# A change to a kernel

A Trainium2 kernel in Tile. Each change is traced through the code before it is run; then its result is given, and at the end why.

## The inputs

From the reference program:

~~~python
kernel_name = 'mk_macaron_d1_jaxref_r4_d3e0fe'
_drawn_inputs = setup_inputs
def setup_inputs(seed: int=0):
    np.random.seed(seed)
    _w = jnp.asarray
    def _L0_attn_setup():
        import jax, jax.numpy as jnp
        import numpy as np
        B_SZ, T, D_IN, H = (8, 256, 256, 256)
        key = jax.random.key(seed)
        ks = jax.random.split(key, 9)
        lim_u = 1.0 / np.sqrt(D_IN)
        return {'x': jax.random.normal(ks[0], (B_SZ, T, D_IN), dtype=jnp.float32), 'W_u': jax.random.uniform(ks[1], (H, D_IN), jnp.float32, -lim_u, lim_u), 'b_u': jax.random.uniform(ks[2], (H,), jnp.float32, -lim_u, lim_u), 'W_g': jax.random.uniform(ks[3], (H, D_IN), jnp.float32, -lim_u, lim_u), 'b_g': jax.random.uniform(ks[4], (H,), jnp.float32, -lim_u, lim_u), 'A': jnp.eye(H, dtype=jnp.float32) * 0.6, 'Bm': jax.random.normal(ks[5], (H, H), dtype=jnp.float32), 'Cm': jax.random.normal(ks[6], (H, H), dtype=jnp.float32), 'D': jax.random.normal(ks[7], (H,), dtype=jnp.float32)}
    _L0_attn_in = _L0_attn_setup()
    def _L0_ffn_setup():
        import math
        import jax, jax.numpy as jnp
        from jax import lax
        import numpy as np
        E = 16
        K = 2
        CF = 1.25
        key = jax.random.key(seed)
        k0, k1, k2, k3, k4 = jax.random.split(key, 5)
        B, S, D, H = (2, 512, 256, 256)
        scale = 0.02
        return {'x': jax.random.normal(k0, (B, S, D), dtype=jnp.float32), 'router_w': jax.random.normal(k1, (D, E), dtype=jnp.float32) * scale, 'gate_w': jax.random.normal(k2, (E, D, H), dtype=jnp.float32) * scale, 'up_w': jax.random.normal(k3, (E, D, H), dtype=jnp.float32) * scale, 'down_w': jax.random.normal(k4, (E, H, D), dtype=jnp.float32) * scale}
    _L0_ffn_in = _L0_ffn_setup()
    _d = {'L0_attn_x': _L0_attn_in['x'], 'L0_attn_W_u': _L0_attn_in['W_u'], 'L0_attn_b_u': _L0_attn_in['b_u'], 'L0_attn_W_g': _L0_attn_in['W_g'], 'L0_attn_b_g': _L0_attn_in['b_g'], 'L0_attn_A': _L0_attn_in['A'], 'L0_attn_Bm': _L0_attn_in['Bm'], 'L0_attn_Cm': _L0_attn_in['Cm'], 'L0_attn_D': _L0_attn_in['D'], 'L0_ffn_router_w': _L0_ffn_in['router_w'], 'L0_ffn_gate_w': _L0_ffn_in['gate_w'], 'L0_ffn_up_w': _L0_ffn_in['up_w'], 'L0_ffn_down_w': _L0_ffn_in['down_w']}
    _x0 = _d['L0_attn_x']
    _d['L0_attn_x'] = jax.random.normal(jax.random.fold_in(jax.random.key(seed), 1), (4, 2048, 256), dtype=_x0.dtype)
    del _x0
    return _d
def setup_inputs(seed=0):
    import zlib
    import numpy as np
    out = dict(_drawn_inputs(seed))
    spreads = {}
    factors = {'L0_attn_b_g': 3.414,
     'L0_attn_D': 3.651,
     'L0_ffn_router_w': 8.0,
     'L0_ffn_gate_w': 8.0,
     'L0_ffn_up_w': 8.0,
     'L0_ffn_down_w': 8.0}
    for name, (base, spread) in spreads.items():
        noise = np.random.default_rng([zlib.crc32(name.encode()), seed]).standard_normal(out[name].shape)
        drawn = base * np.exp(spread * noise) if base else spread * noise
        out[name] = jnp.asarray(drawn.astype(out[name].dtype))
    for name, factor in factors.items():
        out[name] = (out[name] * factor).astype(out[name].dtype)
    return out
~~~

## The kernel

This version passes the check below.

~~~python
from contextlib import ExitStack, nullcontext
import concourse.bass as bass
import concourse.tile as tile
from concourse import mybir
from concourse._compat import with_exitstack
from concourse.masks import make_identity, make_upper_triangular
F32 = mybir.dt.float32
I32 = mybir.dt.int32
AF = mybir.ActivationFunctionType
ALU = mybir.AluOpType
AX = mybir.AxisListType
PSUM = bass.MemoryType.PSUM
DRAM = bass.MemoryType.DRAM
P = 128
D = 256
KC = D // P
E = 16
K = 2
NTOK = 8192
GT = 8
NG = NTOK // (GT * P)
NT = NTOK // P
CAPACITY = 1280
REGION = NTOK + P
NB = (NTOK * K + E * (P - 1)) // P
PER_GROUP = GT * K
EPS = 1e-5
C_TOK, C_EXP, C_W = D, D + 1, D + 3
ROW = D + 8
BATCH = 4
T = NTOK // BATCH
L = 32
NC = T // L
NS = BATCH * NC
SUB = 512
def over_last(ap, n):
    return ap.unsqueeze(len(ap.shape)).to_broadcast([*ap.shape, n])
def over_first(ap, n):
    return ap.unsqueeze(1).to_broadcast([ap.shape[0], n, *ap.shape[1:]])
def window(g):
    first = max(0, PER_GROUP * g - (E - 1))
    return first, (NB if g == NG else PER_GROUP * (g + 1) - (E - 1))
def only_after(tc, group, ins, after):
    for a in after:
        tc.add_manual_dep(
            ins,
            a.name,
            mybir.DependencyInfo(mybir.DependencyClass.Sync, mybir.DependencyReason.DATA),
            reason="rows in common",
        )
    tc.declare_no_dep(ins, group=group, keep=list(after), reason="no rows in common")
    tc.add_to_no_dep_group(group, ins)
@with_exitstack
def macaron_kernel(ctx: ExitStack, tc: tile.TileContext, t: dict, out: bass.AP):
    nc = tc.nc
    const = ctx.enter_context(tc.tile_pool(name="const", bufs=1))
    dram = ctx.enter_context(tc.tile_pool(name="dram", bufs=1, space=DRAM))
    def by_group(rows):
        return rows.rearrange("(g j p) d -> g p j d", j=GT, p=P)
    x_in = by_group(t["x"].flatten_outer_dims())
    mid = dram.tile([NTOK + P, D], F32, name="mid")
    ident = const.tile([P, P], F32, name="ident")
    make_identity(nc, ident)
    before = const.tile([P, P], F32, name="before")
    make_upper_triangular(nc, before, val=1.0, diag=False)
    ones = const.tile([P, P], F32, name="ones")
    nc.vector.memset(ones, 1.0)
    rev = const.tile([P, E], F32, name="rev")
    padio = const.tile([P, E], F32, name="padio")
    blk = const.tile([P, NB + 1], F32, name="blk")
    spare = const.tile([P, 1], I32, name="spare")
    dummy = const.tile([P, 1], I32, name="dummy")
    tri = const.tile([P, E, E], F32, name="tri")
    nc.gpsimd.iota(spare, pattern=[[0, 1]], base=NTOK, channel_multiplier=1)
    nc.gpsimd.iota(dummy, pattern=[[0, 1]], base=E * REGION, channel_multiplier=1)
    tok = const.tile([P, NT], I32, name="tok")
    nc.gpsimd.iota(tok, pattern=[[P, NT]], base=0, channel_multiplier=1)
    with tc.tile_pool(name="count", bufs=1) as cp:
        for dst, step, base, by_p in ((rev, -1, E, 0), (padio, REGION, 0, 1), (blk, 1, 0, 0)):
            i = cp.tile(list(dst.shape), I32, name="i")
            nc.gpsimd.iota(i, pattern=[[step, dst.shape[1]]], base=base, channel_multiplier=by_p)
            nc.vector.tensor_copy(dst, i)
        up = cp.tile([P, E], F32, name="up")
        nc.vector.tensor_scalar(up, rev, -1.0, float(E), ALU.mult, ALU.add)
        nc.vector.tensor_tensor(tri, over_first(up, E), over_last(up, E), ALU.is_le)
    pad = const.tile([P, ROW], F32, name="pad")
    nc.vector.memset(pad, 0.0)
    nc.vector.memset(pad[:, C_EXP : C_EXP + K], -1.0)
    nc.vector.tensor_copy(pad[:, C_TOK : C_TOK + 1].bitcast(I32), spare)
    rw = const.tile([P, KC, E], F32, name="rw")
    nc.scalar.dma_start(rw, t["router_w"].rearrange("(k p) e -> p k e", p=P))
    def load_experts(pool):
        w_gu = pool.tile([P, E, KC, 2, D], F32, name="w_gu")
        w_dn = pool.tile([P, E, KC, D], F32, name="w_dn")
        for e in range(0, E, 4):
            s = slice(e, e + 4)
            for n, w in enumerate(("gate_w", "up_w")):
                nc.scalar.dma_start(
                    w_gu[:, s, :, n, :].rearrange("p e k h -> p (e k) h"),
                    t[w][s].rearrange("e (k p) h -> p (e k) h", p=P),
                )
            nc.scalar.dma_start(
                w_dn[:, s].rearrange("p e k h -> p (e k) h"),
                t["down_w"][s].rearrange("e (k p) h -> p (e k) h", p=P),
            )
        return w_gu, w_dn
    def norm_stats(pool, xt):
        mv = pool.tile([P, GT, 2], F32, name="mv")
        for j in range(GT):
            st = pool.tile([P, nc.vector.BN_STATS_DIM], F32, name="st")
            nc.vector.bn_stats(st, xt[:, j, :])
            nc.vector.bn_aggr(mv[:, j, :], st)
        ve = pool.tile([P, GT], F32, name="ve")
        nc.vector.tensor_scalar_add(ve, mv[:, :, 1], EPS)
        r = pool.tile([P, GT], F32, name="r")
        ri = r.bitcast(I32)
        nc.vector.tensor_single_scalar(ri, ve.bitcast(I32), 1, ALU.logical_shift_right)
        nc.vector.tensor_scalar(ri, ri, -1.0, float(0x5F3759DF), ALU.mult, ALU.add)
        for _ in range(3):
            q = pool.tile([P, GT], F32, name="q")
            nc.vector.scalar_tensor_tensor(q, r, -0.5, r, ALU.mult, ALU.mult)
            nc.vector.tensor_tensor(q, q, ve, ALU.mult)
            rn = pool.tile([P, GT], F32, name="rn")
            nc.vector.scalar_tensor_tensor(rn, q, 1.5, r, ALU.add, ALU.mult)
            r = rn
        return mv, r
    def normalize(dst, src, mv, r, j):
        nc.vector.tensor_scalar(dst, src, mv[:, j, 0:1], r[:, j : j + 1], ALU.subtract, ALU.mult)
    class Half:
        def __init__(self, f, acc):
            self.f, self.acc = f, acc
            self.x_disp = dram.tile([E * REGION + P, ROW], F32, name=f"x_disp{f}")
            self.scatters = [[] for _ in range(NG + 1)]
            self.sums = []
            self.inits = []
            self.stack = ExitStack()
            enter = self.stack.enter_context
            self.sm = enter(tc.tile_pool(name=f"fsm{f}", bufs=2))
            self.xn = enter(tc.tile_pool(name=f"fxn{f}", bufs=2))
            self.xt = enter(tc.tile_pool(name=f"fxt{f}", bufs=3))
            self.one = enter(tc.tile_pool(name=f"fone{f}", bufs=1))
            self.ps_t = enter(tc.tile_pool(name=f"fpt{f}", bufs=3, space=PSUM))
            self.ps_r = enter(tc.tile_pool(name=f"fpr{f}", bufs=1, space=PSUM))
            self.ps = self.xep = self.wp = None
            self.fe = self.one.tile([P, NB + 1], F32, name="fe")
            self.fr = self.one.tile([P, NB + 1], F32, name="fr")
            nc.vector.memset(self.fe, 0.0)
            nc.vector.memset(self.fr, 0.0)
            self.full = self.one.tile([P, E], F32, name="full0")
            nc.vector.memset(self.full, 0.0)
            self.cum = None
            self.n = None
            self.loads, self.products = [], []
            self.nb = 0
            self.scatter(dummy, pad, 0)
        def scatter(self, idx, src, g):
            i = nc.gpsimd.indirect_dma_start(
                out=self.x_disp[:, :],
                out_offset=bass.IndirectOffsetOnAxis(ap=idx, axis=0),
                in_=src,
                in_offset=None,
            ).ins
            only_after(tc, f"rows{self.f}", i, [])
            self.scatters[g].append(i)
        def group(self, g, xt):
            sm = self.sm
            mv, r = norm_stats(sm, xt)
            xn = self.xn.tile([P, GT, ROW], F32, name="xn")
            lg = self.ps_r.tile([P, GT, E], F32, name="lg")
            nc.vector.memset(xn[:, :, C_W + K :], 0.0)
            nc.vector.tensor_copy(
                xn[:, :, C_TOK].bitcast(I32), tok[:, g * GT : (g + 1) * GT]
            )
            for j in range(GT):
                normalize(xn[:, j, 0:D], xt[:, j, :], mv, r, j)
                pt = self.ps_t.tile([P, KC, P], F32, name="pt")
                for k in range(KC):
                    nc.tensor.transpose(pt[:, k, :], xn[:, j, k * P : (k + 1) * P], ident)
                xj = self.xt.tile([P, KC, P], F32, name="xt")
                nc.scalar.copy(xj, pt)
                for k in range(KC):
                    nc.tensor.matmul(
                        lg[:, j, :], lhsT=xj[:, k, :], rhs=rw[:, k, :], start=k == 0, stop=k == KC - 1
                    )
            top = sm.tile([P, GT, K], F32, name="top")
            sel = sm.tile([P, GT, K], F32, name="sel")
            oh = sm.tile([P, GT, K, E], F32, name="oh")
            rest = lg
            for k in range(K):
                nc.vector.tensor_reduce(top[:, :, k], rest, AX.X, ALU.max)
                eq = sm.tile([P, GT, E], F32, name="eq")
                nc.vector.tensor_tensor(eq, rest, over_last(top[:, :, k], E), ALU.is_equal)
                nc.vector.tensor_tensor(eq, eq, over_first(rev, GT), ALU.mult)
                nc.vector.tensor_reduce(sel[:, :, k], eq, AX.X, ALU.max)
                nc.vector.tensor_tensor(
                    oh[:, :, k, :], over_first(rev, GT), over_last(sel[:, :, k], E), ALU.is_equal
                )
                if k < K - 1:
                    rest = sm.tile([P, GT, E], F32, name="rest")
                    nc.vector.scalar_tensor_tensor(
                        rest, oh[:, :, k, :], -1e30, lg, ALU.mult, ALU.add
                    )
            p = sm.tile([P, GT, E], F32, name="p")
            nc.vector.tensor_tensor(p, lg, over_last(top[:, :, 0], E), ALU.subtract)
            nc.scalar.activation(p, p, AF.Exp)
            rs = sm.tile([P, GT], F32, name="rs")
            nc.vector.tensor_reduce(rs, p, AX.X, ALU.add)
            nc.vector.reciprocal(rs, rs)
            pk = sm.tile([P, GT, K], F32, name="pk")
            nc.vector.tensor_tensor(pk, top, over_last(top[:, :, 0], K), ALU.subtract)
            nc.scalar.activation(pk, pk, AF.Exp)
            nc.vector.scalar_tensor_tensor(pk, pk, 0.5, over_last(rs, K), ALU.mult, ALU.mult)
            cum = sm.tile([P, GT + 1, K * E], F32, name="cum")
            if g == 0:
                nc.vector.memset(cum[:, 0, :], 0.0)
            else:
                nc.vector.tensor_copy(cum[:, 0, :], self.cum[:, GT, :])
            ohf = oh.rearrange("p j k e -> p j (k e)")
            for j in range(GT):
                nc.vector.tensor_tensor(cum[:, j + 1, :], cum[:, j, :], ohf[:, j, :], ALU.add)
            self.cum = cum
            pr = self.ps_r.tile([P, GT, K, E], F32, name="pr")
            prf = pr.rearrange("p j k e -> p (j k e)")
            nc.tensor.matmul(
                prf, lhsT=before, rhs=ohf.rearrange("p j s -> p (j s)"), start=True, stop=False
            )
            nc.tensor.matmul(
                prf,
                lhsT=ones,
                rhs=cum[:, 0:GT, :].rearrange("p j s -> p (j s)"),
                start=False,
                stop=True,
            )
            rk = sm.tile([P, GT, K, E], F32, name="rk")
            nc.scalar.copy(rk, pr)
            both = sm.tile([P, GT, E], F32, name="both")
            nc.vector.tensor_tensor(both, rk[:, :, 0, :], rk[:, :, 1, :], ALU.add)
            m = sm.tile([P, GT, K, E], F32, name="m")
            for k in range(K):
                nc.vector.tensor_tensor(m[:, :, k, :], oh[:, :, k, :], both, ALU.mult)
            pos = sm.tile([P, GT, K], F32, name="pos")
            nc.vector.tensor_reduce(pos, m, AX.X, ALU.add)
            nc.vector.tensor_tensor(rk, rk, oh, ALU.mult)
            mine = sm.tile([P, GT, K], F32, name="mine")
            nc.vector.tensor_reduce(mine, rk, AX.X, ALU.add)
            nc.vector.scalar_tensor_tensor(
                xn[:, :, C_W : C_W + K], mine, float(CAPACITY), pk, ALU.is_lt, ALU.mult
            )
            nc.vector.tensor_scalar(
                xn[:, :, C_EXP : C_EXP + K], sel, -1.0, float(E), ALU.mult, ALU.add
            )
            rowf = sm.tile([P, GT, K], F32, name="rowf")
            nc.vector.scalar_tensor_tensor(rowf, sel, -float(REGION), pos, ALU.mult, ALU.add)
            row = sm.tile([P, GT, K], I32, name="row")
            nc.vector.tensor_scalar_add(row, rowf, float(E * REGION))
            for j in range(GT):
                for k in range(K):
                    self.scatter(row[:, j, k : k + 1], xn[:, j, :], g)
            tot = self.ps_r.tile([P, K * E], F32, name="pr")
            nc.tensor.matmul(tot, lhsT=ones, rhs=cum[:, GT, :], start=True, stop=True)
            cnt = sm.tile([P, K, E], F32, name="cnt")
            nc.scalar.copy(cnt.rearrange("p k e -> p (k e)"), tot)
            n = sm.tile([P, E], F32, name="n")
            nc.vector.tensor_tensor(n, cnt[:, 0, :], cnt[:, 1, :], ALU.add)
            self.n = n
            ni = sm.tile([P, E], I32, name="ni")
            nc.vector.tensor_copy(ni, n)
            nc.vector.tensor_single_scalar(ni, ni, 7, ALU.logical_shift_right)
            full = sm.tile([P, E], F32, name="full")
            nc.vector.tensor_copy(full, ni)
            new = sm.tile([P, E], F32, name="new")
            nc.vector.tensor_tensor(new, full, self.full, ALU.subtract)
            self.list_blocks(g, self.full, new)
            self.full = full
        def list_blocks(self, g, old, new):
            sm = self.sm
            lo = max(0, PER_GROUP * g - (E - 1))
            hi = min(PER_GROUP * (g + 1), NB + 1) if g < NG else NB + 1
            w = hi - lo
            bs = blk[:, lo:hi]
            base = sm.tile([P, 1], F32, name="base")
            nc.vector.tensor_reduce(base, old, AX.X, ALU.add)
            tr = sm.tile([P, E, E], F32, name="tr")
            nc.vector.tensor_tensor(tr, tri, over_first(new, E), ALU.mult)
            end = sm.tile([P, E], F32, name="end")
            nc.vector.tensor_reduce(end, tr, AX.X, ALU.add)
            nc.vector.tensor_scalar(end, end, base[:, 0:1], None, ALU.add)
            q = sm.tile([P, E], F32, name="qb")
            nc.vector.tensor_tensor(q, old, new, ALU.add)
            nc.vector.tensor_tensor(q, q, end, ALU.subtract)
            dq = sm.tile([P, E], F32, name="dq")
            nc.vector.memset(dq[:, E - 1 : E], 0.0)
            nc.vector.tensor_tensor(dq[:, : E - 1], q[:, 1:], q[:, : E - 1], ALU.subtract)
            le = sm.tile([P, w, E], F32, name="le")
            nc.vector.tensor_tensor(le, over_first(end, w), over_last(bs, E), ALU.is_le)
            eb = sm.tile([P, w], F32, name="eb")
            nc.vector.tensor_reduce(eb, le, AX.X, ALU.add)
            nc.vector.tensor_tensor(le, le, over_first(dq, w), ALU.mult)
            mb = sm.tile([P, w], F32, name="mb")
            nc.vector.tensor_reduce(mb, le, AX.X, ALU.add)
            nc.vector.scalar_tensor_tensor(mb, mb, q[:, 0:1], bs, ALU.add, ALU.add)
            row = sm.tile([P, w], F32, name="rowb")
            nc.vector.tensor_scalar_mul(row, eb, float(REGION))
            nc.vector.scalar_tensor_tensor(row, mb, float(P), row, ALU.mult, ALU.add)
            ok = sm.tile([P, w], F32, name="ok")
            nc.vector.tensor_scalar(ok, bs, base[:, 0:1], None, ALU.is_ge)
            nc.vector.scalar_tensor_tensor(
                ok, eb, float(E) - 0.5, ok, ALU.is_lt, ALU.mult
            )
            for dst, src in ((self.fe, eb), (self.fr, row)):
                nc.vector.tensor_tensor(src, src, ok, ALU.mult)
                nc.vector.tensor_tensor(dst[:, lo:hi], dst[:, lo:hi], src, ALU.add)
            if g == NG:
                none = sm.tile([P, w], F32, name="none")
                nc.vector.tensor_scalar(
                    none, bs, end[:, E - 1 : E], float(E * REGION), ALU.is_ge, ALU.mult
                )
                nc.vector.tensor_tensor(
                    self.fr[:, lo:hi], self.fr[:, lo:hi], none, ALU.add
                )
        def end_groups(self):
            sm = self.sm
            padr = sm.tile([P, E], I32, name="padr")
            nc.vector.tensor_tensor(padr, self.n, padio, ALU.add)
            for e in range(E):
                self.scatter(padr[:, e : e + 1], pad, NG)
            new = sm.tile([P, E], F32, name="new")
            nc.vector.scalar_tensor_tensor(
                new, self.full, -float(P), self.n, ALU.mult, ALU.add
            )
            nc.vector.tensor_single_scalar(new, new, 0.5, ALU.is_ge)
            self.list_blocks(NG, self.full, new)
        def open_experts(self, w_gu, w_dn):
            enter = self.stack.enter_context
            f = self.f
            self.w_gu, self.w_dn = w_gu, w_dn
            self.xep = enter(tc.tile_pool(name=f"exe{f}", bufs=6))
            self.wp = enter(tc.tile_pool(name=f"ew{f}", bufs=3))
            self.maps = enter(tc.tile_pool(name=f"em{f}", bufs=2))
            self.ps = enter(tc.tile_pool(name=f"ep{f}", bufs=2, space=PSUM))
            self.ps_o = enter(tc.tile_pool(name=f"eo{f}", bufs=1, space=PSUM))
        def blocks(self, g):
            lo, hi = window(g)
            n = hi - lo
            emap = self.maps.tile([1, n], I32, name="emap")
            rmap = self.maps.tile([1, n], I32, name="rmap")
            eb = self.maps.tile([P, n], F32, name="ebs")
            nc.vector.tensor_copy(emap, self.fe[0:1, lo:hi])
            nc.vector.tensor_copy(rmap, self.fr[0:1, lo:hi])
            nc.vector.tensor_copy(eb, self.fe[:, lo:hi])
            loads, products, wp, ps = self.loads, self.products, self.wp, self.ps
            for b in range(n):
                with tc.issue_after(loads[-4]) if len(loads) >= 4 else nullcontext():
                    row = nc.sync.value_load(rmap[0:1, b : b + 1], min_val=0, max_val=E * REGION)
                with tc.issue_after(products[-2]) if len(products) >= 2 else nullcontext():
                    e = nc.tensor.value_load(emap[0:1, b : b + 1], min_val=0, max_val=E - 1)
                xe = self.xep.tile([P, ROW], F32, name="xe")
                load = nc.sync.dma_start(xe, self.x_disp[bass.ds(row, P), :]).ins
                only_after(tc, f"rows{self.f}", load, sum(self.scatters[: g + 1], []))
                loads.append(load)
                pt = self.ps_t.tile([P, KC, P], F32, name="pt")
                for k in range(KC):
                    nc.tensor.transpose(pt[:, k, :], xe[:, k * P : (k + 1) * P], ident)
                xt = wp.tile([P, KC, P], F32, name="xt")
                nc.scalar.copy(xt, pt)
                wk = wp.tile([P, K], F32, name="wk")
                w = wp.tile([P, 1], F32, name="w")
                nc.vector.scalar_tensor_tensor(
                    wk,
                    xe[:, C_EXP : C_EXP + K],
                    eb[:, b : b + 1],
                    xe[:, C_W : C_W + K],
                    ALU.is_equal,
                    ALU.mult,
                )
                nc.vector.tensor_tensor(w, wk[:, 0:1], wk[:, 1:2], ALU.add)
                gu = ps.tile([P, 2, D], F32, name="gu")
                for k in range(KC):
                    nc.tensor.matmul(
                        gu.rearrange("p n h -> p (n h)"),
                        lhsT=xt[:, k, :],
                        rhs=self.w_gu[:, bass.ds(e, 1), k].rearrange("p a n h -> p (a n h)"),
                        start=k == 0,
                        stop=k == KC - 1,
                    )
                h = wp.tile([P, D], F32, name="h")
                nc.scalar.activation(h, gu[:, 0, :], AF.Silu)
                nc.vector.tensor_tensor(h, h, gu[:, 1, :], ALU.mult)
                pht = self.ps_t.tile([P, KC, P], F32, name="pt")
                for k in range(KC):
                    nc.tensor.transpose(pht[:, k, :], h[:, k * P : (k + 1) * P], ident)
                ht = wp.tile([P, KC, P], F32, name="ht")
                nc.vector.tensor_copy(ht, pht)
                po = self.ps_o.tile([P, D], F32, name="po")
                for k in range(KC):
                    last = nc.tensor.matmul(
                        po,
                        lhsT=ht[:, k, :],
                        rhs=self.w_dn[:, bass.ds(e, 1), k].rearrange("p a d -> p (a d)"),
                        start=k == 0,
                        stop=k == KC - 1,
                    )
                products.append(last.ins)
                ye = wp.tile([P, D], F32, name="ye")
                nc.scalar.mul(ye, po, w[:, 0:1])
                add = nc.gpsimd.indirect_dma_start(
                    out=self.acc[:, :],
                    out_offset=bass.IndirectOffsetOnAxis(
                        ap=xe[:, C_TOK : C_TOK + 1].bitcast(I32), axis=0
                    ),
                    in_=ye,
                    in_offset=None,
                    compute_op=ALU.add,
                ).ins
                new = self.inits[: g + 1] if b == 0 else []
                only_after(tc, f"sums{self.f}", add, self.sums[-1:] + new)
                self.sums.append(add)
        def start_sums(self, g, xt):
            i = nc.sync.dma_start(by_group(self.acc[0:NTOK, :])[g], xt).ins
            only_after(tc, f"sums{self.f}", i, [])
            self.inits.append(i)
        def close(self):
            self.stack.close()
    with tc.tile_pool(name="weights1", bufs=1, side="right") as wpool:
        w_gu, w_dn = load_experts(wpool)
        half1 = Half(1, mid)
        half1.open_experts(w_gu, w_dn)
        xp = half1.stack.enter_context(tc.tile_pool(name="xp", bufs=3))
        for g in range(NG):
            xt = xp.tile([P, GT, D], F32, name="x")
            nc.sync.dma_start(xt, x_in[g])
            half1.start_sums(g, xt)
            half1.group(g, xt)
            if g == NG - 1:
                half1.end_groups()
            if g:
                half1.blocks(g - 1)
        half1.blocks(NG - 1)
        half1.blocks(NG)
        half1.close()
    right = ExitStack()
    xpool = right.enter_context(tc.tile_pool(name="x", bufs=1, side="right"))
    xg = {}
    spool = right.enter_context(tc.tile_pool(name="states", bufs=1, side="right"))
    s_all = spool.tile([P, KC, NTOK], F32, name="s_all")
    def at_step(h, i):
        return s_all[:, h, :].rearrange("p (n i) -> p i n", i=L)[:, i, :]
    awp = right.enter_context(tc.tile_pool(name="aw", bufs=1, side="right"))
    def load_square(name, pool=awp):
        w = pool.tile([P, KC, D], F32, name=name)
        nc.scalar.dma_start(w, t[name].rearrange("(k p) d -> p k d", p=P))
        return w
    cm_t = load_square("Cm_t")
    d_b = awp.tile([P, D], F32, name="d_b")
    nc.scalar.dma_start(d_b, t["D"].partition_broadcast(P))
    with ExitStack() as scan:
        sw = scan.enter_context(tc.tile_pool(name="sw", bufs=1))
        wu_t, wg_t, bm_t = (load_square(n, sw) for n in ("Wu_t", "Wg_t", "Bm_t"))
        bias = {}
        for n in ("b_u", "b_g"):
            bias[n] = sw.tile([P, KC], F32, name=n)
            nc.scalar.dma_start(bias[n], t[n])
        pow_t = {}
        a_t = pow_t[1] = load_square("A_t", sw)
        with ExitStack() as ustack:
            enter = ustack.enter_context
            sm = enter(tc.tile_pool(name="usm", bufs=2))
            xnp = enter(tc.tile_pool(name="uxn", bufs=3))
            big = enter(tc.tile_pool(name="ubig", bufs=1))
            sgp = enter(tc.tile_pool(name="usg", bufs=2))
            pwp = enter(tc.tile_pool(name="upw", bufs=2))
            ps_t = enter(tc.tile_pool(name="upt", bufs=2, space=PSUM))
            ps_u = enter(tc.tile_pool(name="upu", bufs=4, space=PSUM))
            ps_p = enter(tc.tile_pool(name="upp", bufs=2, space=PSUM))
            def times(lhsT, rhs, h, pool, name):
                ps = pool.tile([P, rhs.shape[-1]], F32, name=name)
                for k in range(KC):
                    nc.tensor.matmul(
                        ps,
                        lhsT=lhsT[:, k, h * P : (h + 1) * P],
                        rhs=rhs[:, k, :],
                        start=k == 0,
                        stop=k == KC - 1,
                    )
                return ps
            for g in range(NG):
                xg[g] = xpool.tile([P, GT, D], F32, name=f"x{g}")
                nc.sync.dma_start(xg[g], by_group(mid[0:NTOK, :])[g])
                mv, r = norm_stats(sm, xg[g])
                xt = big.tile([P, KC, GT * P], F32, name="xt")
                for j in range(GT):
                    xn = xnp.tile([P, D], F32, name="xn")
                    normalize(xn, xg[g][:, j, :], mv, r, j)
                    pt = ps_t.tile([P, KC, P], F32, name="pt")
                    for k in range(KC):
                        nc.tensor.transpose(pt[:, k, :], xn[:, k * P : (k + 1) * P], ident)
                    nc.scalar.copy(xt[:, :, j * P : (j + 1) * P], pt)
                subs = [slice(s, s + SUB) for s in range(0, GT * P, SUB)]
                u = big.tile([P, KC, GT * P], F32, name="u")
                for s in subs:
                    for h in range(KC):
                        ps = times(wu_t, xt[:, :, s], h, ps_u, "ps")
                        nc.scalar.activation(u[:, h, s], ps, AF.Gelu, bias=bias["b_u"][:, h : h + 1])
                for s in subs:
                    for h in range(KC):
                        ps = times(wg_t, xt[:, :, s], h, ps_u, "ps")
                        sg = sgp.tile([P, SUB], F32, name="sg")
                        nc.scalar.activation(sg, ps, AF.Sigmoid, bias=bias["b_g"][:, h : h + 1])
                        nc.vector.tensor_tensor(u[:, h, s], u[:, h, s], sg, ALU.mult)
                for s in subs:
                    t0 = g * GT * P + s.start
                    for h in range(KC):
                        ps = times(bm_t, u[:, :, s], h, ps_u, "ps")
                        nc.vector.tensor_copy(s_all[:, h, t0 : t0 + SUB], ps)
            m = load_square("A", pwp)
            mt = a_t
            power = 1
            while power < T // 2:
                power *= 2
                sq = pwp.tile([P, KC, D], F32, name="sq") if power < T // 2 else None
                sq_t = (sw if power >= L else pwp).tile(
                    [P, KC, D], F32, name=f"pow{power}" if power >= L else "sq_t"
                )
                for h in range(KC):
                    nc.scalar.copy(sq_t[:, h, :], times(m, mt, h, ps_p, "pp"))
                    if sq is not None:
                        nc.scalar.copy(sq[:, h, :], times(mt, m, h, ps_p, "pp"))
                m, mt = sq, sq_t
                pow_t[power] = sq_t
        fp = scan.enter_context(tc.tile_pool(name="sf", bufs=2))
        gp = scan.enter_context(tc.tile_pool(name="sg", bufs=1))
        pss = scan.enter_context(tc.tile_pool(name="sps", bufs=2, space=PSUM))
        def step(lhsT, rhs, n):
            ps = [pss.tile([P, NS], F32, name=f"ps{h}") for h in range(KC)]
            for k in range(KC):
                for h in range(KC):
                    nc.tensor.matmul(
                        ps[h][:, :n],
                        lhsT=lhsT[:, k, h * P : (h + 1) * P],
                        rhs=rhs[k],
                        start=k == 0,
                        stop=k == KC - 1,
                    )
            return ps
        carry = [gp.tile([P, BATCH, NC + 1], F32, name=f"carry{h}") for h in range(KC)]
        for h in range(KC):
            nc.vector.memset(carry[h][:, :, 0:1], 0.0)
        f = [at_step(h, 0) for h in range(KC)]
        for i in range(1, L):
            ps = step(a_t, f, NS)
            nf = []
            for h in range(KC):
                if i < L - 1:
                    dst = fp.tile([P, NS], F32, name=f"f{h}")
                    nc.vector.tensor_tensor(dst, ps[h], at_step(h, i), ALU.add)
                    nf.append(dst)
                else:
                    nc.vector.tensor_tensor(
                        carry[h][:, :, 1:],
                        ps[h].rearrange("p (b c) -> p b c", b=BATCH),
                        at_step(h, i).rearrange("p (b c) -> p b c", b=BATCH),
                        ALU.add,
                    )
            f = nf
        s = 1
        while s < NC:
            n = NC - s
            ps = step(pow_t[L * s], [c[:, :, 1 : 1 + n] for c in carry], BATCH * n)
            for h in range(KC):
                dst = carry[h][:, :, 1 + s :]
                nc.vector.tensor_tensor(
                    dst, ps[h][:, : BATCH * n].rearrange("p (b c) -> p b c", b=BATCH), dst, ALU.add
                )
            s *= 2
        f = [c[:, :, 0:NC] for c in carry]
        for i in range(L):
            ps = step(a_t, f, NS)
            f = []
            for h in range(KC):
                dst = fp.tile([P, NS], F32, name=f"f{h}")
                nc.vector.tensor_tensor(dst, ps[h], at_step(h, i), ALU.add)
                nc.scalar.copy(at_step(h, i), dst)
                f.append(dst)
    half2 = Half(2, out)
    with tc.tile_pool(name="yt", bufs=3) as ytp, tc.tile_pool(
        name="yps", bufs=3, space=PSUM
    ) as yps:
        for g in range(NG):
            for j in range(GT):
                t0 = (g * GT + j) * P
                py = yps.tile([P, D], F32, name="py")
                for k in range(KC):
                    nc.tensor.matmul(
                        py,
                        lhsT=s_all[:, k, t0 : t0 + P],
                        rhs=cm_t[:, k, :],
                        start=k == 0,
                        stop=k == KC - 1,
                    )
                yt = ytp.tile([P, D], F32, name="yt")
                nc.vector.tensor_tensor(yt, py, d_b, ALU.add)
                nc.vector.tensor_tensor(xg[g][:, j, :], xg[g][:, j, :], yt, ALU.add)
            half2.start_sums(g, xg[g])
            half2.group(g, xg[g])
    half2.end_groups()
    right.close()
    with tc.tile_pool(name="weights2", bufs=1, side="right") as wpool:
        w_gu, w_dn = load_experts(wpool)
        half2.open_experts(w_gu, w_dn)
        for g in range(NG + 1):
            half2.blocks(g)
        half2.close()
def kernel(
    L0_attn_x,
    L0_attn_W_u,
    L0_attn_b_u,
    L0_attn_W_g,
    L0_attn_b_g,
    L0_attn_A,
    L0_attn_Bm,
    L0_attn_Cm,
    L0_attn_D,
    L0_ffn_router_w,
    L0_ffn_gate_w,
    L0_ffn_up_w,
    L0_ffn_down_w,
):
    import numpy as np
    import concourse.bacc as bacc
    from concourse.bass_utils import run_bass_kernel_spmd
    def turned(w):
        return np.ascontiguousarray(np.asarray(w).T)
    def by_partition(b):
        return turned(np.asarray(b).reshape(KC, P))
    arrays = {
        "x": np.asarray(L0_attn_x),
        "Wu_t": turned(L0_attn_W_u),
        "Wg_t": turned(L0_attn_W_g),
        "b_u": by_partition(L0_attn_b_u),
        "b_g": by_partition(L0_attn_b_g),
        "A": np.asarray(L0_attn_A),
        "A_t": turned(L0_attn_A),
        "Bm_t": turned(L0_attn_Bm),
        "Cm_t": turned(L0_attn_Cm),
        "D": np.asarray(L0_attn_D),
        "router_w": np.asarray(L0_ffn_router_w),
        "gate_w": np.asarray(L0_ffn_gate_w),
        "up_w": np.asarray(L0_ffn_up_w),
        "down_w": np.asarray(L0_ffn_down_w),
    }
    arrays = {f"in_{n}_dram": np.ascontiguousarray(a) for n, a in arrays.items()}
    nc = bacc.Bacc("TRN2", target_bir_lowering=False, num_devices=1)
    aps = {
        n[3:-5]: nc.dram_tensor(n, a.shape, mybir.dt.from_np(a.dtype), kind="ExternalInput").ap()
        for n, a in arrays.items()
    }
    out = nc.dram_tensor("out_dram", (NTOK + P, D), F32, kind="ExternalOutput").ap()
    with tile.TileContext(nc) as tc:
        macaron_kernel(tc, aps, out)
    r = run_bass_kernel_spmd(nc, [arrays], core_ids=[0])
    return r.results[0]["out_dram"][:NTOK].reshape(BATCH, T, D)
~~~

## The check

Each version is built for the chip and then run in the instruction-level simulator with its race detector on. The run must end, and the outputs must be finite and agree with the reference within bounds. A version can fail by a data race, a semaphore race, a deadlock, NaN or inf, wrong values, a read of memory that it has not written, or a refusal by the build. The simulator fills memory that was never written with NaN and refuses most reads of bytes that still belong to an earlier tile. Tile gives a tile its slot at its first write; tiles of one tag take their slots in the order in which the code first writes them, while other ready work may be reordered; a deadlock over slots is found when the kernel is built. The race detector takes semaphore waits and drains, with what follows from them, as order. Queue order serves between TensorE's matmuls and transposes, except in the row-tile case below; on another engine it does not order a compute instruction's write after an earlier compute instruction's read, whatever the distance. It also counts as data races, when nothing orders them, two engines on one PSUM bank and 32-partition quadrant, reads included; two matmuls from different row tiles of one tiling mode into one bank and quadrant; and two Pool instructions in which different Q7 cores both read or both write the same 16 partitions, the cores being counted from each operand's start partition. A wait on an engine's compute instruction covers its earlier compute instructions. Most reads of SBUF or PSUM bytes last written under another tensor's name are refused, padding included.

## Change 1, to the kernel above

~~~diff
--- before.py
+++ after.py
@@ -24,6 +24,7 @@
 REGION = NTOK + P
 NB = (NTOK * K + E * (P - 1)) // P
 PER_GROUP = GT * K
+LAST = NB - (PER_GROUP * NG - (E - 1))
 EPS = 1e-5
 C_TOK, C_EXP, C_W = D, D + 1, D + 3
 ROW = D + 8
@@ -58,7 +59,7 @@
     def by_group(rows):
         return rows.rearrange("(g j p) d -> g p j d", j=GT, p=P)
     x_in = by_group(t["x"].flatten_outer_dims())
-    mid = dram.tile([NTOK + P, D], F32, name="mid")
+    out_v = by_group(out.flatten_outer_dims())
     ident = const.tile([P, P], F32, name="ident")
     make_identity(nc, ident)
     before = const.tile([P, P], F32, name="before")
@@ -68,15 +69,19 @@
     rev = const.tile([P, E], F32, name="rev")
     padio = const.tile([P, E], F32, name="padio")
     blk = const.tile([P, NB + 1], F32, name="blk")
-    spare = const.tile([P, 1], I32, name="spare")
+    spare = const.tile([P, 1], F32, name="spare")
     dummy = const.tile([P, 1], I32, name="dummy")
     tri = const.tile([P, E, E], F32, name="tri")
-    nc.gpsimd.iota(spare, pattern=[[0, 1]], base=NTOK, channel_multiplier=1)
     nc.gpsimd.iota(dummy, pattern=[[0, 1]], base=E * REGION, channel_multiplier=1)
-    tok = const.tile([P, NT], I32, name="tok")
-    nc.gpsimd.iota(tok, pattern=[[P, NT]], base=0, channel_multiplier=1)
+    tok = const.tile([P, NT], F32, name="tok")
     with tc.tile_pool(name="count", bufs=1) as cp:
-        for dst, step, base, by_p in ((rev, -1, E, 0), (padio, REGION, 0, 1), (blk, 1, 0, 0)):
+        for dst, step, base, by_p in (
+            (rev, -1, E, 0),
+            (padio, REGION, 0, 1),
+            (blk, 1, 0, 0),
+            (spare, 0, K * NTOK, 1),
+            (tok, K * P, 0, K),
+        ):
             i = cp.tile(list(dst.shape), I32, name="i")
             nc.gpsimd.iota(i, pattern=[[step, dst.shape[1]]], base=base, channel_multiplier=by_p)
             nc.vector.tensor_copy(dst, i)
@@ -86,7 +91,7 @@
     pad = const.tile([P, ROW], F32, name="pad")
     nc.vector.memset(pad, 0.0)
     nc.vector.memset(pad[:, C_EXP : C_EXP + K], -1.0)
-    nc.vector.tensor_copy(pad[:, C_TOK : C_TOK + 1].bitcast(I32), spare)
+    nc.vector.tensor_copy(pad[:, C_TOK : C_TOK + 1], spare)
     rw = const.tile([P, KC, E], F32, name="rw")
     nc.scalar.dma_start(rw, t["router_w"].rearrange("(k p) e -> p k e", p=P))
     def load_experts(pool):
@@ -127,18 +132,18 @@
     def normalize(dst, src, mv, r, j):
         nc.vector.tensor_scalar(dst, src, mv[:, j, 0:1], r[:, j : j + 1], ALU.subtract, ALU.mult)
     class Half:
-        def __init__(self, f, acc):
-            self.f, self.acc = f, acc
+        def __init__(self, f):
+            self.f = f
             self.x_disp = dram.tile([E * REGION + P, ROW], F32, name=f"x_disp{f}")
+            self.puts = []
             self.scatters = [[] for _ in range(NG + 1)]
-            self.sums = []
-            self.inits = []
-            self.stack = ExitStack()
-            enter = self.stack.enter_context
+            self.y_disp = dram.tile([K * NTOK + LAST * P, D], F32, name=f"y_disp{f}")
+            self.whole, self.front, self.back = ExitStack(), ExitStack(), ExitStack()
+            self.one = self.whole.enter_context(tc.tile_pool(name=f"fone{f}", bufs=1))
+            enter = self.front.enter_context
             self.sm = enter(tc.tile_pool(name=f"fsm{f}", bufs=2))
             self.xn = enter(tc.tile_pool(name=f"fxn{f}", bufs=2))
             self.xt = enter(tc.tile_pool(name=f"fxt{f}", bufs=3))
-            self.one = enter(tc.tile_pool(name=f"fone{f}", bufs=1))
             self.ps_t = enter(tc.tile_pool(name=f"fpt{f}", bufs=3, space=PSUM))
             self.ps_r = enter(tc.tile_pool(name=f"fpr{f}", bufs=1, space=PSUM))
             self.ps = self.xep = self.wp = None
@@ -168,9 +173,7 @@
             xn = self.xn.tile([P, GT, ROW], F32, name="xn")
             lg = self.ps_r.tile([P, GT, E], F32, name="lg")
             nc.vector.memset(xn[:, :, C_W + K :], 0.0)
-            nc.vector.tensor_copy(
-                xn[:, :, C_TOK].bitcast(I32), tok[:, g * GT : (g + 1) * GT]
-            )
+            nc.vector.tensor_copy(xn[:, :, C_TOK], tok[:, g * GT : (g + 1) * GT])
             for j in range(GT):
                 normalize(xn[:, j, 0:D], xt[:, j, :], mv, r, j)
                 pt = self.ps_t.tile([P, KC, P], F32, name="pt")
@@ -330,15 +333,19 @@
             )
             nc.vector.tensor_single_scalar(new, new, 0.5, ALU.is_ge)
             self.list_blocks(NG, self.full, new)
-        def open_experts(self, w_gu, w_dn):
-            enter = self.stack.enter_context
+        def open_experts(self, w_gu, w_dn, ps_t=None):
+            enter = self.back.enter_context
             f = self.f
             self.w_gu, self.w_dn = w_gu, w_dn
             self.xep = enter(tc.tile_pool(name=f"exe{f}", bufs=6))
             self.wp = enter(tc.tile_pool(name=f"ew{f}", bufs=3))
             self.maps = enter(tc.tile_pool(name=f"em{f}", bufs=2))
             self.ps = enter(tc.tile_pool(name=f"ep{f}", bufs=2, space=PSUM))
-            self.ps_o = enter(tc.tile_pool(name=f"eo{f}", bufs=1, space=PSUM))
+            if ps_t is None:
+                self.ps_t = enter(tc.tile_pool(name=f"et{f}", bufs=3, space=PSUM))
+            self.ps_o = enter(
+                tc.tile_pool(name=f"eo{f}", bufs=1 if ps_t else 2, space=PSUM)
+            )
         def blocks(self, g):
             lo, hi = window(g)
             n = hi - lo
@@ -348,6 +355,7 @@
             nc.vector.tensor_copy(emap, self.fe[0:1, lo:hi])
             nc.vector.tensor_copy(rmap, self.fr[0:1, lo:hi])
             nc.vector.tensor_copy(eb, self.fe[:, lo:hi])
+            f = self.f
             loads, products, wp, ps = self.loads, self.products, self.wp, self.ps
             for b in range(n):
                 with tc.issue_after(loads[-4]) if len(loads) >= 4 else nullcontext():
@@ -372,8 +380,25 @@
                     xe[:, C_W : C_W + K],
                     ALU.is_equal,
                     ALU.mult,
-                )
-                nc.vector.tensor_tensor(w, wk[:, 0:1], wk[:, 1:2], ALU.add)
+                    accum_out=w,
+                )
+                at = xe[:, C_TOK : C_TOK + 1]
+                if g == NG:
+                    off = wp.tile([P, 1], F32, name="off")
+                    nc.vector.tensor_scalar(
+                        off, at, float(K * NTOK), float(b * P), ALU.is_ge, ALU.mult
+                    )
+                    nc.vector.tensor_tensor(off, off, at, ALU.add)
+                    at = off
+                to = wp.tile([P, 1], I32, name="to")
+                nc.vector.scalar_tensor_tensor(
+                    to,
+                    xe[:, C_EXP + 1 : C_EXP + 2],
+                    eb[:, b : b + 1],
+                    at,
+                    ALU.is_equal,
+                    ALU.add,
+                )
                 gu = ps.tile([P, 2, D], F32, name="gu")
                 for k in range(KC):
                     nc.tensor.matmul(
@@ -403,33 +428,32 @@
                 products.append(last.ins)
                 ye = wp.tile([P, D], F32, name="ye")
                 nc.scalar.mul(ye, po, w[:, 0:1])
-                add = nc.gpsimd.indirect_dma_start(
-                    out=self.acc[:, :],
-                    out_offset=bass.IndirectOffsetOnAxis(
-                        ap=xe[:, C_TOK : C_TOK + 1].bitcast(I32), axis=0
-                    ),
+                put = nc.gpsimd.indirect_dma_start(
+                    out=self.y_disp[:, :],
+                    out_offset=bass.IndirectOffsetOnAxis(ap=to, axis=0),
                     in_=ye,
                     in_offset=None,
-                    compute_op=ALU.add,
                 ).ins
-                new = self.inits[: g + 1] if b == 0 else []
-                only_after(tc, f"sums{self.f}", add, self.sums[-1:] + new)
-                self.sums.append(add)
-        def start_sums(self, g, xt):
-            i = nc.sync.dma_start(by_group(self.acc[0:NTOK, :])[g], xt).ins
-            only_after(tc, f"sums{self.f}", i, [])
-            self.inits.append(i)
-        def close(self):
-            self.stack.close()
+                only_after(tc, f"outputs{f}", put, [])
+                self.puts.append(put)
+        def combine(self, pool, g, xt):
+            yv = self.y_disp[0 : K * NTOK, :].rearrange("(g j p k) d -> g p j k d", j=GT, p=P, k=K)
+            n = GT // 2
+            for i in range(0, GT, n):
+                y = pool.tile([P, n, K, D], F32, name="y")
+                load = nc.sync.dma_start(y, yv[g, :, i : i + n]).ins
+                only_after(tc, f"outputs{self.f}", load, self.puts)
+                for k in range(K):
+                    xs = xt[:, i : i + n, :]
+                    nc.vector.tensor_tensor(xs, xs, y[:, :, k, :], ALU.add)
     with tc.tile_pool(name="weights1", bufs=1, side="right") as wpool:
         w_gu, w_dn = load_experts(wpool)
-        half1 = Half(1, mid)
-        half1.open_experts(w_gu, w_dn)
-        xp = half1.stack.enter_context(tc.tile_pool(name="xp", bufs=3))
+        half1 = Half(1)
+        half1.open_experts(w_gu, w_dn, half1.ps_t)
+        xp = half1.back.enter_context(tc.tile_pool(name="xp", bufs=3))
         for g in range(NG):
             xt = xp.tile([P, GT, D], F32, name="x")
             nc.sync.dma_start(xt, x_in[g])
-            half1.start_sums(g, xt)
             half1.group(g, xt)
             if g == NG - 1:
                 half1.end_groups()
@@ -437,10 +461,12 @@
                 half1.blocks(g - 1)
         half1.blocks(NG - 1)
         half1.blocks(NG)
-        half1.close()
+        half1.back.close()
+        half1.front.close()
+        half1.whole.close()
+    xpool = ctx.enter_context(tc.tile_pool(name="x", bufs=1))
+    xg = {}
     right = ExitStack()
-    xpool = right.enter_context(tc.tile_pool(name="x", bufs=1, side="right"))
-    xg = {}
     spool = right.enter_context(tc.tile_pool(name="states", bufs=1, side="right"))
     s_all = spool.tile([P, KC, NTOK], F32, name="s_all")
     def at_step(h, i):
@@ -465,6 +491,7 @@
         with ExitStack() as ustack:
             enter = ustack.enter_context
             sm = enter(tc.tile_pool(name="usm", bufs=2))
+            yp = enter(tc.tile_pool(name="uy", bufs=2))
             xnp = enter(tc.tile_pool(name="uxn", bufs=3))
             big = enter(tc.tile_pool(name="ubig", bufs=1))
             sgp = enter(tc.tile_pool(name="usg", bufs=2))
@@ -485,7 +512,8 @@
                 return ps
             for g in range(NG):
                 xg[g] = xpool.tile([P, GT, D], F32, name=f"x{g}")
-                nc.sync.dma_start(xg[g], by_group(mid[0:NTOK, :])[g])
+                nc.sync.dma_start(xg[g], x_in[g])
+                half1.combine(yp, g, xg[g])
                 mv, r = norm_stats(sm, xg[g])
                 xt = big.tile([P, KC, GT * P], F32, name="xt")
                 for j in range(GT):
@@ -581,7 +609,7 @@
                 nc.vector.tensor_tensor(dst, ps[h], at_step(h, i), ALU.add)
                 nc.scalar.copy(at_step(h, i), dst)
                 f.append(dst)
-    half2 = Half(2, out)
+    half2 = Half(2)
     with tc.tile_pool(name="yt", bufs=3) as ytp, tc.tile_pool(
         name="yps", bufs=3, space=PSUM
     ) as yps:
@@ -600,16 +628,21 @@
                 yt = ytp.tile([P, D], F32, name="yt")
                 nc.vector.tensor_tensor(yt, py, d_b, ALU.add)
                 nc.vector.tensor_tensor(xg[g][:, j, :], xg[g][:, j, :], yt, ALU.add)
-            half2.start_sums(g, xg[g])
             half2.group(g, xg[g])
     half2.end_groups()
+    half2.front.close()
     right.close()
     with tc.tile_pool(name="weights2", bufs=1, side="right") as wpool:
         w_gu, w_dn = load_experts(wpool)
         half2.open_experts(w_gu, w_dn)
         for g in range(NG + 1):
             half2.blocks(g)
-        half2.close()
+        half2.back.close()
+        half2.whole.close()
+    with tc.tile_pool(name="yo", bufs=4) as yop:
+        for g in range(NG):
+            half2.combine(yop, g, xg[g])
+            nc.scalar.dma_start(out_v[g], xg[g])
 def kernel(
     L0_attn_x,
     L0_attn_W_u,
@@ -654,8 +687,8 @@
         n[3:-5]: nc.dram_tensor(n, a.shape, mybir.dt.from_np(a.dtype), kind="ExternalInput").ap()
         for n, a in arrays.items()
     }
-    out = nc.dram_tensor("out_dram", (NTOK + P, D), F32, kind="ExternalOutput").ap()
+    out = nc.dram_tensor("out_dram", (BATCH, T, D), F32, kind="ExternalOutput").ap()
     with tile.TileContext(nc) as tc:
         macaron_kernel(tc, aps, out)
     r = run_bass_kernel_spmd(nc, [arrays], core_ids=[0])
-    return r.results[0]["out_dram"][:NTOK].reshape(BATCH, T, D)
+    return r.results[0]["out_dram"]
~~~

### Trace

1. Hunks in order.
- `LAST = NB - (PER_GROUP*NG - (E-1))`: NB = (16384+2032)//128 = 143, LAST = 143-113 = 30.
- `mid` goes; `out_v` views `out`.
- `spare`, `tok` become F32, filled in the `count` loop: spare = 16384+p, tok = 256c+2p.
- `pad` and `xn` take the token column as F32.
- `Half` gains `y_disp` (16384+3840 = 20224 rows), `puts`, three stacks; `fone` opens first.
- `open_experts`: with `ps_t is None` it opens a PSUM pool `et` (bufs=3), and `eo` gets bufs 2.
- `blocks`: `accum_out=w` replaces the add; new tiles `off`, `to`; the accumulating scatter becomes a plain scatter into `y_disp`.
- `start_sums` and `close` go; `combine` is new.
- Pool `x` moves to the left side under `ctx`; pool `uy` is added; `xg[g]` loads `x_in` and combines.
- `half2.front.close()` comes before the experts; final pool `yo`; store on the scalar queue; `out` is (4,2048,256).

2. Token index. Token t = (g*8+j)*128+p; column c = g*8+j of `tok` holds 256c+2p = 2t. The view `"(g j p k) d"` puts (t,k) at row 2t+k. The largest value, 20223, is below 2^24, so F32 holds every index exactly.

3. `to` = (`xe[:, C_EXP+1]` == eb) + at. For a real row in a block of expert e: second choice equal to e gives 2t+1, otherwise 2t. The two choices differ, since `rest` adds -1e30 to the first. Is any (t,k) row of `y_disp` left unwritten? `group` scatters both k regardless of `CAPACITY`; a dropped pair has weight 0 but still a row and a block. `window` spans 0..1, 1..17, and so on to 97..113, then 113..143: every block once. All 16384 rows are written before `combine` reads them.

4. Pad rows. C_EXP holds -1, never equal to eb ≥ 0, so `to` = at. For g = NG, `off` = (at ≥ 16384)·128b + at. b = 0: 16384+p; b = 15: 18304+p; b = 29: 20096+p, top 20223, the last row of `y_disp`. In the shorter pad tail of a partial block the values p are distinct. Can a pad row appear for g < NG, where no offset is added? After group g, pairs = 2048(g+1); full blocks ≥ 16(g+1)-15, which is exactly `hi` of `window(g)`. Those windows hold full blocks only. No two puts name the same row, so `only_after(tc, f"outputs{f}", put, [])` drops no needed order.

5. `combine`: `only_after(..., load, self.puts)` adds a Sync dependency on every put. `yv[g, :, i:i+n]` has shape [128,4,2,256], equal to `y`. `xs` and `y` both start at partition 0, so the two-input rule for quadrants is met. The weight `w` is the sum of `wk` along the free axis through `accum_out`; whether the builder takes that argument on `scalar_tensor_tensor` is not in the printed lines.

6. SBUF in the `ustack` phase, bytes per partition: const about 4.7 KiB; `x` 8×8192 = 64 KiB; `s_all` 64 KiB; `aw` 3 KiB; `sw` Wu, Wg, Bm, A_t 8 KiB plus pow32..pow1024 12 KiB; `usm` under 1 KiB; `uxn` 3; `ubig` 16; `usg` 4; `upw` three tags × 2 × 2 = 12; `uy` 2×8192 = 16. Sum about 208 KiB, close to the limit, so in bytes with per-tile padding ignored: const 512×3 + 64×2 + 576 + 4 + 4 + 1024 + 256 + 1056 + 128 = 4712; 65536×2 = 131072; 3072; 8192+16+12288 = 20496; usm 2×(64+24+32×4) = 432; 3072; 16384; 4096; 12288; 16384. Total 212008 bytes against about 212992 usable by the Trainium skill page "SBUF — State Buffer". It fits by under 1 KiB, and padding could eat that; this stays open as a possible refusal.

7. Second expert phase SBUF: `x` 64 KiB stays live beside `weights2`: w_gu 65536 + w_dn 32768 = 96 KiB, const 4.7, `fone` 1.2, `exe` 6×1056, `ew` about 12 KiB. Near 185 KiB; room remains because `front` was closed.

8. PSUM banks, 8 per partition, each tag padded to a bank. First half: `fpt` tag pt [128,2,128] F32 = 1 KiB, 3 bufs = 3 banks; `fpr` tags lg, pr = 2; `ep` tag gu [128,2,256] = 2 KiB, 2 bufs = 2; `eo` bufs `1 if ps_t else 2` with `half1.ps_t` passed = 1. Total 8, as before the change.

9. Second half, front: `fpt` 3 + `fpr` 2 + `yps` 3 = 8. `yps` closes with its `with`, and `half2.front.close()` frees 5. Does the expert phase fit? `half2.open_experts(w_gu, w_dn)` passes no `ps_t`: `ep` 2, `et` 3 (tag pt), `eo` 2 (tag po, 1 KiB padded to a bank each) = 7 banks. Within 8.

10. Names that outlive `front`. `blocks` reads `self.fe`, `self.fr` from `fone`, on `whole`, still open. `self.ps_t` is reassigned to `et` in the second half. `self.full` and `self.n` are last read in `end_groups`, before the close. `self.maps`, `xep`, `wp` belong to `back`.

11. Closing order on the left side. First half opens fone, front, back (with xp) and closes back, front, whole: reverse order. Then `x` opens under `ctx`; the scan pools open and close above it. Second half: fone, front, yt/yps, close yt, front; back opens over fone; back then whole close; `yo` opens over `x`. Right side: states, aw close before weights2 opens. All nested.

12. Slots. `off` and `to` are tags of `ew` with 3 bufs, written and read within one trip; `to` is freed by its put, which waits only on `ye` of the same trip. With `uy` bufs=2, each `y` is read by two adds that need only `xg[g]` and that `y`. No cycle forms. `xe` is now released by vector reads and transposes alone.

13. Removed orders. The `sums` chain guarded accumulation into `mid` and `out`; neither accumulate remains. `out_v[g]` is written once per g, 8 disjoint stores, each after the adds into `xg[g]` through tile dependency. `half2.group` reads `xg[g]` before the later adds write it, tracked on the tile. The sum per token is x + two weighted rows, the same as before.

14. Weighing. Indices, coverage, PSUM counts and closing order all close. The riskiest new access is the `combine` load of `y_disp`, closed by `only_after(tc, f"outputs{self.f}", load, self.puts)` and by the full coverage of step 3. What stays open is a build refusal from the 212008-byte total of step 6 or from `accum_out`; neither is shown by the printed lines. The version should pass.

Verdict before the run: it passes the check (chance of passing: 62 in 100).

### Result

The version passed the check. It also gave the right result on a Trainium2 chip.

## Why change 1 passed

A near version failed with a data race:

~~~text
RaceCondition: Single-core race (core 0)
WRITE(y_disp1_126) without proper synchronization with prior op WRITE(y_disp1_126) that updates DMASW6_49 to 576, but this WRITE only waited on DMASW6_49 >= 560. Both are SDMA packets (numbered per (queue, engine) ring, over the whole run, in the order their producers registered them): prior is packet #286 on SWDGE queue 0 (qPoolDynamic) engine 0; current is packet #287 on SWDGE queue 0 (qPoolDynamic) engine 0: same ring (engine 0), but no packet from #286 up to (not including) #287 carries DMB or WB, and a bit on the later packet itself orders nothing before it. Remedy: DMB or WB on the earli [cut]
[cut]
~~~

From that version to this one:

~~~diff
--- before.py
+++ after.py
@@ -25,4 +25,5 @@
 NB = (NTOK * K + E * (P - 1)) // P
 PER_GROUP = GT * K
+LAST = NB - (PER_GROUP * NG - (E - 1))
 EPS = 1e-5
 C_TOK, C_EXP, C_W = D, D + 1, D + 3
@@ -137,5 +138,5 @@
             self.puts = []
             self.scatters = [[] for _ in range(NG + 1)]
-            self.y_disp = dram.tile([K * NTOK + P, D], F32, name=f"y_disp{f}")
+            self.y_disp = dram.tile([K * NTOK + LAST * P, D], F32, name=f"y_disp{f}")
             self.whole, self.front, self.back = ExitStack(), ExitStack(), ExitStack()
             self.one = self.whole.enter_context(tc.tile_pool(name=f"fone{f}", bufs=1))
@@ -382,4 +383,12 @@
                     accum_out=w,
                 )
+                at = xe[:, C_TOK : C_TOK + 1]
+                if g == NG:
+                    off = wp.tile([P, 1], F32, name="off")
+                    nc.vector.tensor_scalar(
+                        off, at, float(K * NTOK), float(b * P), ALU.is_ge, ALU.mult
+                    )
+                    nc.vector.tensor_tensor(off, off, at, ALU.add)
+                    at = off
                 to = wp.tile([P, 1], I32, name="to")
                 nc.vector.scalar_tensor_tensor(
@@ -387,5 +396,5 @@
                     xe[:, C_EXP + 1 : C_EXP + 2],
                     eb[:, b : b + 1],
-                    xe[:, C_TOK : C_TOK + 1],
+                    at,
                     ALU.is_equal,
                     ALU.add,
~~~

The weak place is the scatter into `y_disp`. `only_after(tc, f"outputs{f}", put, [])` declares the puts free of each other, so two puts must never name one row. Real rows go to 2t or 2t+1, each once. Pad rows carry `spare` = 16384+p, and they appear only in `blocks(NG)`: after group g at least 16(g+1)-15 blocks are full, which is the upper end of `window(g)`.

The near version had `y_disp` of `K * NTOK + P` rows and used `xe[:, C_TOK : C_TOK + 1]` directly, so pad rows of different blocks in the last window all went to rows 16384..16511. The message reports two writes to `y_disp1_126` in packets #286 and #287 on one ring, the second waiting for 560 where the first brings the semaphore to 576; the puts are the only writers of `y_disp`, and only the pad rows of that window can share a row, so both writes are puts of `blocks(NG)`. Message and the Trainium skill page "DMA: Bandwidth & Descriptors" agree: the same queue does not order DMA writes.

This version adds `off` = (at ≥ `K * NTOK`)·`b * P` + at when `g == NG`, and sizes `y_disp` with `LAST * P`, LAST = 143-113 = 30. Block b owns rows 16384+128b onward; b = 29 ends at 20223, the last row. The original kernel shared its pad rows safely because `self.sums[-1:]` chained the accumulating scatters.

The trace in hindsight. Step 4 decided it: the per-block offset `off`, the bound 20223, and the proof that earlier windows hold full blocks only. Step 6 adds up; its "usm 2×(64+24+32×4) = 432" takes `BN_STATS_DIM` as 6, which is not printed. Step 12 is false in "`to` is freed by its put, which waits only on `ye`": the put also waits on `to` itself. Step 14 named the `combine` load as the riskiest new access, while the near version failed at the puts. The result settles both open doubts: the 212008-byte total fits, and the builder takes `accum_out` on `scalar_tensor_tensor`, which step 5 had left to unprinted lines.

To carry over. When a chained accumulating scatter is replaced by plain scatters declared independent, list the destination rows of every scatter, pad rows included, and check that no two share a row and that the highest row fits the tensor.
